# A change to a kernel

A Trainium2 kernel in Tile for eight cores. Each change is traced through the code before it is run; then its result is given, and at the end why.

## The inputs

From the reference program:

~~~python
kernel_name = 'mk_macaron_d1_jaxref_r8_64c3c9'
_drawn_inputs = setup_float32
def setup_float32(seed: int=0):
    np.random.seed(seed)
    _w = jnp.asarray
    def _L0_attn_setup():
        import jax, jax.numpy as jnp
        import numpy as np
        import math
        DIM = 128
        HEADS = 16
        DIM_K = DIM // HEADS
        SEQ = 256
        def _rope_tables(seq_len, dim):
            pos = jnp.arange(seq_len, dtype=jnp.float32)[:, None]
            freqs = jnp.exp(jnp.arange(0, dim, 2, dtype=jnp.float32) * (-math.log(10000.0) / dim))
            ang = pos * freqs
            return (jnp.cos(ang), jnp.sin(ang))
        def _apply_rope(x, cos, sin):
            even = x[..., ::2]
            odd = x[..., 1::2]
            return jnp.concatenate([even * cos - odd * sin, even * sin + odd * cos], axis=-1)
        key = jax.random.key(0)
        ks = jax.random.split(key, 6)
        B, S, D = (2, SEQ, DIM)
        scale = 1.0 / math.sqrt(D)
        return {'x': jax.random.normal(ks[0], (B, S, D), dtype=jnp.float32), 'wq': jax.random.normal(ks[1], (D, D), dtype=jnp.float32) * scale, 'wk': jax.random.normal(ks[2], (D, D), dtype=jnp.float32) * scale, 'wv': jax.random.normal(ks[3], (D, D), dtype=jnp.float32) * scale, 'wo_w': jax.random.normal(ks[4], (D, D), dtype=jnp.float32) * scale, 'wo_b': jax.random.normal(ks[5], (D,), dtype=jnp.float32) * 0.01}
    _L0_attn_in = _L0_attn_setup()
    def _L0_ffn_setup():
        import jax, jax.numpy as jnp
        import numpy as np
        E = 16
        K = 4
        B, S, H, I = (4, 128, 128, 256)
        key = jax.random.key(0)
        k0, k1, k2, k3 = jax.random.split(key, 4)
        scale = 0.02
        return {'hidden_states': jax.random.normal(k0, (B, S, H), jnp.float32), 'router_w': jax.random.normal(k1, (H, E), jnp.float32) * scale, 'router_b': jnp.zeros((E,), jnp.float32), 'w1': jax.random.normal(k2, (E, H, I), jnp.float32) * scale, 'b1': jnp.zeros((E, I), jnp.float32), 'w2': jax.random.normal(k3, (E, I, H), jnp.float32) * scale, 'b2': jnp.zeros((E, H), jnp.float32)}
    _L0_ffn_in = _L0_ffn_setup()
    _d = {'L0_attn_x': _L0_attn_in['x'], 'L0_attn_wq': _L0_attn_in['wq'], 'L0_attn_wk': _L0_attn_in['wk'], 'L0_attn_wv': _L0_attn_in['wv'], 'L0_attn_wo_w': _L0_attn_in['wo_w'], 'L0_attn_wo_b': _L0_attn_in['wo_b'], 'L0_ffn_router_w': _L0_ffn_in['router_w'], 'L0_ffn_router_b': _L0_ffn_in['router_b'], 'L0_ffn_w1': _L0_ffn_in['w1'], 'L0_ffn_b1': _L0_ffn_in['b1'], 'L0_ffn_w2': _L0_ffn_in['w2'], 'L0_ffn_b2': _L0_ffn_in['b2']}
    _x0 = _d['L0_attn_x']
    _d['L0_attn_x'] = jax.random.normal(jax.random.fold_in(jax.random.key(0), 1), (1, 2048, 128), dtype=_x0.dtype)
    del _x0
    return _d
def setup_float32(seed=0):
    import zlib
    import numpy as np
    out = dict(_drawn_inputs(seed))
    spreads = {'L0_ffn_router_b': (0.0, 0.1), 'L0_ffn_b1': (0.0, 0.8), 'L0_ffn_b2': (0.0, 0.1)}
    factors = {'L0_attn_wo_b': 4.698, 'L0_ffn_w1': 2.998, 'L0_ffn_w2': 2.694}
    for name, (base, spread) in spreads.items():
        noise = np.random.default_rng([zlib.crc32(name.encode()), seed]).standard_normal(out[name].shape)
        drawn = base * np.exp(spread * noise) if base else spread * noise
        out[name] = jnp.asarray(drawn.astype(out[name].dtype))
    for name, factor in factors.items():
        out[name] = (out[name] * factor).astype(out[name].dtype)
    return out
def setup_inputs():
    return {k: jnp.asarray(v).astype(jnp.bfloat16) for k, v in setup_float32(0).items()}
~~~

## The kernel

This version passes the check below. Parts that the changes do not touch are left out, as marked.

~~~python
import math
import numpy as np
import concourse.bass as bass
from concourse import mybir
BF = mybir.dt.bfloat16
F32 = mybir.dt.float32
U32 = mybir.dt.uint32
ALU = mybir.AluOpType
ACTF = mybir.ActivationFunctionType
AX = mybir.AxisListType
E, I, H = 16, 256, 128
NH, DK = 16, 8
KC = 128 + NH * 9
LIMIT = 70.0
GROUPS = [list(range(8))]
def input_shard_spec():
    return {"L0_attn_x": (None, ("core_a", "core_b", "hbm"), None)}
def _rope_table():
    pos = np.arange(2048, dtype=np.float32)[:, None]
    freqs = np.exp(np.arange(0, 128, 2, dtype=np.float32) * (-math.log(10000.0) / 128)).astype(np.float32)
    ang = (pos * freqs).astype(np.float32)
    cos, sin = np.cos(ang), np.sin(ang)
# ... lines 23 to 30 left out
def _consts():
    ident = np.eye(128, dtype=np.float32)
    mask = np.zeros((128, 4), np.float32)
    mask[np.arange(128), (np.arange(128) // 8) % 4] = 1.0
    iota = np.tile(np.arange(16, dtype=np.uint32), (128, 4)).view(np.float32)
    return np.concatenate([ident, mask, iota], axis=1)
def kernel(tc, ins, outs):
    nc = tc.nc
    ET = mybir.EngineType
# ... lines 40 to 43 left out
    with ExitStack() as ctx:
        P = ctx.enter_context(tc.sbuf_pool(name="persist", bufs=1))
        W = ctx.enter_context(tc.sbuf_pool(name="work", bufs=2))
        HB = ctx.enter_context(tc.sbuf_pool(name="hid", bufs=8))
        JB = ctx.enter_context(tc.sbuf_pool(name="hidj", bufs=4))
        SM = ctx.enter_context(tc.sbuf_pool(name="small", bufs=4))
        PB = ctx.enter_context(tc.sbuf_pool(name="probs", bufs=4))
        PSP = ctx.enter_context(tc.psum_pool(name="ps", bufs=1))
        count = [0]
        def bank(b, shape, nm, dt=F32):
            count[0] += 1
            return PSP.tile(shape, dt, name=f"{nm}_{count[0]}", offset=2048 * b)
        x_bf = P.tile([128, 2, H], BF, name="x_bf")
        cst = P.tile([128, 196], F32, name="cst")
        ident = cst[:, 0:128]
        maskj = cst[:, 128:132]
        iota4 = cst[:, 132:196].bitcast(U32).rearrange("p (j e) -> p j e", j=4)
        b1p = P.tile([128, I], BF, name="b1p")
        b1T = P.tile([128, 2, E], F32, name="b1T")
        ind = [P.tile([128, 4, 128], BF, name=f"ind{u}") for u in range(4)]
        warm = P.tile([128, 512], BF, name="warm")
        econ = P.tile([128, 3], F32, name="econ")
        nhalf = P.tile([128, 1], F32, name="nhalf")
        w1 = [P.tile([128, 4, I], BF, name=f"w1_{j}") for j in range(4)]
        w2 = [P.tile([128, 4, I], BF, name=f"w2_{j}") for j in range(4)]
        rw = P.tile([128, E], BF, name="rw")
        rwf = P.tile([128, E], F32, name="rwf")
        identb = P.tile([128, 128], BF, name="identb")
        maskT = P.tile([128, 4, 128], BF, name="maskT")
        rb = P.tile([128, E], BF, name="rb")
        b2r = P.tile([16, H], BF, name="b2r")
        wraw = P.tile([128, 4, 128], BF, name="wraw")
        wob = P.tile([128, H], BF, name="wob")
        rope = P.tile([128, 2, 256], F32, name="rope")
# ... lines 78 to 81 left out
        def load_w1(j, eng):
            eng.dma_start(out=w1[j][:], in_=ins["L0_ffn_w1"][4 * j:4 * j + 4, :, :].rearrange("e h i -> h e i"))
        def load_w2(j, eng):
            eng.dma_start(out=w2[j][:], in_=ins["L0_ffn_w2"][4 * j:4 * j + 4, :, :].rearrange("e (p c) h -> p e (c h)", c=2))
        def row(ap, n):
            return ap.rearrange("(o e) -> o e", o=1).broadcast_to([128, n])
# ... lines 88 to 107 left out
        nc.sync.dma_start(out=wob[:], in_=row(ins["L0_attn_wo_b"][:], H))
        def ind_copy(u):
            nc.scalar.copy(out=ind[u][:], in_=ident[:, 4 * u:4 * u + 4].unsqueeze(2).broadcast_to([128, 4, 128]))
        pool_pid = nc.gpsimd.partition_id()
        pool_slot = [(pool_pid + (i + 1)) % 8 for i in range(7)]
        def warm_up(n, b):
            wps = bank(b, [128, 512], "wps")
            for _ in range(n):
                nc.tensor.matmul(wps[:], lhsT=warm[:, 0:128], rhs=warm[:], start=True, stop=True)
        warm_up(6, 7)
        def ln_stats(src):
            st = SM.tile([128, 6], F32, tag="st", name="st")
            nc.vector.bn_stats(out=st[:], in_=src)
            mv = SM.tile([128, 2], F32, tag="mv", name="mv")
            nc.vector.bn_aggr(out=mv[:], in_=st[:])
            rs = SM.tile([128, 1], F32, tag="rs", name="rs")
            ve = SM.tile([128, 1], F32, tag="ve", name="ve")
            nc.vector.tensor_scalar_add(ve[:], mv[:, 1:2], 1e-5)
            nc.gpsimd.tensor_tensor(out=rs[:], in0=ve[:], in1=nhalf[:], op=ALU.pow)
            return mv, rs
        def ln_apply(src, dst, mv, rs):
            nc.vector.tensor_scalar(out=dst, in0=src, scalar1=mv[:, 0:1], scalar2=rs[:], op0=ALU.subtract, op1=ALU.mult)
        class Moe:
            def __init__(self, t, xs, nm, xT, ps, hps, pos, engs, share=(), merge=(4, 1)):
                self.share, self.merge = share, merge
                self.t, self.xs, self.nm = t, xs, f"{nm}{t}"
                self.ps, self.hps, self.pos = ps, hps, pos
                self.xTf_copy, self.c_copy = engs
                self.hT, self.hp, self.po, self.added, self.pooled = {}, {}, {}, 0, False
                self.xT = xT[:, t * 128:(t + 1) * 128]
                self.acc = [P.tile([128, H], F32, name=f"acc{self.nm}_{k}") for k in range(3)]
            def pre(self):
                mv, rs = ln_stats(self.xs)
                yield
                xn = W.tile([128, H], F32, tag="xn", name="xn")
                ln_apply(self.xs, xn[:], mv, rs)
                ch = bank(self.ps, [128, 512], "ch")
                pt, pl, pc, pb = ch[:, 0:128], ch[:, 128:144], ch[0:16, 144:272], ch[:, 272:400]
                nc.tensor.transpose(out=pt, in_=xn[:], identity=ident)
                nc.vector.tensor_copy(out=self.xT, in_=pt)
                xTf = W.tile([128, H], F32, tag="xTf", name="xTf")
                self.xTf_copy(out=xTf[:], in_=pt)
                yield
                nc.tensor.matmul(pl, lhsT=xTf[:], rhs=rwf[:], start=True, stop=True)
                lg = SM.tile([128, E], F32, tag="lg", name="lg")
                nc.vector.tensor_tensor(out=lg[:], in0=pl, in1=rb[:], op=ALU.add)
                for _ in self.weights(lg[:]):
                    pass
                yield
                nc.tensor.transpose(out=pc, in_=self.cw[:], identity=ident)
                cT = SM.tile([16, 128], BF, tag="cT", name="cT")
                self.c_copy(out=cT[:], in_=pc)
                yield
                nc.tensor.matmul(pb, lhsT=cT[:], rhs=b2r[:], start=True, stop=True)
                pbS = W.tile([128, H], F32, tag="pbS", name="pbS")
                self.c_copy(out=pbS[:], in_=pb)
                self.pool_add(pbS)
                yield
            def weights(self, lg):
                v8 = SM.tile([128, 8], F32, tag="v8", name="v8")
                nc.vector.max(out=v8[:], in_=lg)
                z = SM.tile([128, 3], F32, tag="z", name="z")
                nc.vector.tensor_tensor(out=z[:], in0=v8[:, 1:4], in1=v8[:, 0:1].broadcast_to([128, 3]), op=ALU.subtract)
                ez = P.tile([128, 4], F32, name=f"ez{self.nm}")
                nc.gpsimd.memset(ez[:, 0:1], 1.0)
                nc.gpsimd.tensor_tensor(out=ez[:, 1:4], in0=econ[:], in1=z[:], op=ALU.pow)
                i8 = SM.tile([128, 8], U32, tag="i8", name="i8")
                nc.vector.max_index(out=i8[:], in_max=v8[:], in_values=lg)
                eq = SM.tile([128, 4, E], F32, tag="eq", name="eq")
                nc.vector.tensor_tensor(out=eq[:], in0=iota4, in1=i8[:, 0:4].unsqueeze(2).broadcast_to([128, 4, E]), op=ALU.is_equal)
                yield
                ssum = SM.tile([128, 1], F32, tag="ssum", name="ssum")
                nc.vector.tensor_reduce(out=ssum[:], in_=ez[:], axis=AX.X, op=ALU.add)
                eqw = SM.tile([128, 4, E], F32, tag="eqw", name="eqw")
                nc.vector.tensor_tensor(out=eqw[:], in0=eq[:], in1=ez[:].unsqueeze(2).broadcast_to([128, 4, E]), op=ALU.mult)
                ri = SM.tile([128, 1], F32, tag="ri", name="ri")
                nc.vector.reciprocal(out=ri[:], in_=ssum[:])
                em = SM.tile([128, E], F32, tag="em", name="em")
                nc.vector.tensor_reduce(out=em[:], in_=eqw[:].rearrange("p j e -> p e j"), axis=AX.X, op=ALU.add)
                self.cw = P.tile([128, E], F32, name=f"cw{self.nm}")
                nc.vector.tensor_scalar(out=self.cw[:], in0=em[:], scalar1=ri[:], scalar2=0.5, op0=ALU.mult, op1=ALU.mult)
            def bias(self, u):
                hp = bank(self.hps[u], [128, 2, 4, 128], "hp")
                for c in range(2):
                    nc.tensor.matmul(hp[:, c, :, :], lhsT=b1p[:].rearrange("e (p c) -> e c p", c=2)[:, c, :],
                                     rhs=ind[u][:], start=True, stop=True, skip_group_check=True)
                self.hp[u] = hp
            def l1(self, u):
                if u not in self.hp:
                    self.bias(u)
                hp = self.hp.pop(u)
                for c in range(2):
                    for ee in range(4):
                        wt = w1[u][:, ee, :].rearrange("h (p c) -> h c p", c=2)
                        nc.tensor.matmul(hp[:, c, ee, :], lhsT=wt[:, c, :], rhs=self.xT, start=False, stop=True,
                                         skip_group_check=True)
                hT = HB.tile([128, 2, 4, 128], BF, tag="hT", name="hT")
                nc.scalar.activation(out=hT[:].rearrange("p c e n -> p (c e n)"), in_=hp[:].rearrange("p c e n -> p (c e n)"), func=ACTF.Gelu)
                self.hT[u] = [[hT[:, c, ee, :] for c in range(2)] for ee in range(4)]
            def l2(self, u):
                hT = self.hT.pop(u)
                po = bank(self.pos[u], [128, 4, H], "po")
                for ee in range(4):
                    for c in range(2):
                        nc.tensor.matmul(po[:, ee, :], lhsT=hT[ee][c], rhs=w2[u][:, ee, c * 128:(c + 1) * 128],
                                         start=(c == 0), stop=(c == 1))
                self.po[u] = {ee: po[:, ee, :] for ee in range(4)}
            def pool_add(self, what):
                acc = self.acc[2][:]
                nc.gpsimd.tensor_tensor(out=acc, in0=acc if self.pooled else self.xs, in1=what[:], op=ALU.add)
                self.pooled = True
            def by_pool(self, po, cw):
                tmp = W.tile([128, H], F32, tag="tmp", name="tmp")
                nc.scalar.activation(out=tmp[:], in_=po, func=ACTF.Copy, scale=cw)
                self.pool_add(tmp)
            def add(self, u):
                po = self.po.pop(u)
                self.added += 1
                for ee in po:
                    e = 4 * u + ee
                    cw = self.cw[:, e:e + 1]
                    if (u, ee) in self.share:
                        self.by_pool(po[ee], cw)
                        continue
                    acc = self.acc[ee % 2]
                    if self.added == 1 and ee < 2:
                        nc.vector.tensor_scalar(out=acc[:], in0=po[ee], scalar1=cw, scalar2=None, op0=ALU.mult)
                    else:
                        nc.vector.scalar_tensor_tensor(out=acc[:], in0=po[ee], scalar=cw, in1=acc[:],
                                                       op0=ALU.mult, op1=ALU.add)
                    if (self.added, ee) == self.merge:
                        nc.vector.tensor_tensor(out=acc[:], in0=acc[:], in1=self.acc[2][:], op=ALU.add)
            def add_last(self, u, y, other, send):
                po, (a, b, c) = self.po.pop(u), self.acc
                for ee, acc in ((0, a), (1, b), (2, a), (None, b), (3, a)):
                    if ee == 2:
                        other.final_sum(y[0][:])
                        send(0)
                    if ee is None:
                        nc.vector.tensor_tensor(out=b[:], in0=b[:], in1=c[:], op=ALU.add)
                    else:
                        nc.vector.scalar_tensor_tensor(out=acc[:], in0=po[ee], scalar=self.cw[:, 4 * u + ee:4 * u + ee + 1], in1=acc[:],
                                                       op0=ALU.mult, op1=ALU.add)
                self.final(y[1][:])
            def final(self, dst):
                nc.vector.tensor_tensor(out=dst, in0=self.acc[0][:], in1=self.acc[1][:], op=ALU.add)
        w1c = P.tile([128, E, I], BF, name="w1c")
        rwc = P.tile([128, E], BF, name="rwc")
        rw2 = P.tile([128, E], F32, name="rw2")
        xn2 = [P.tile([128, H], F32, name=f"xn2_{t}") for t in range(2)]
        c_dram = nc.dram_tensor("c_scratch", [E, 128], BF, kind="Internal")
        def fold_biases():
            nc.vector.tensor_tensor(out=rw2[:], in0=rwf[:], in1=rwc[:], op=ALU.subtract)
            nc.vector.tensor_copy(out=rw2[0:1, :], in_=rb[0:1, :])
            yield
            for j in range(4):
                for k in range(2):
                    w = w1[j][:, 2 * k:2 * k + 2, :]
                    nc.vector.tensor_tensor(out=w, in0=w, in1=w1c[:, 4 * j + 2 * k:4 * j + 2 * k + 2, :], op=ALU.subtract)
                nc.sync.dma_start(out=w1[j][0:1, :, :], in_=ins["L0_ffn_b1"][4 * j:4 * j + 4, :].rearrange("(o e) i -> o e i", o=1))
                yield
        class Moe2(Moe):
            def pre(self):
                mv, rs = ln_stats(self.xs)
                yield
                xn = xn2[self.t]
                ln_apply(self.xs[:, 1:H], xn[:, 1:H], mv, rs)
                ch = bank(self.ps, [128, 400], "ch")
                pt, pl, pc, pb = ch[:, 0:128], ch[:, 128:144], ch[0:16, 144:272], ch[:, 272:400]
                nc.tensor.transpose(out=pt, in_=xn[:], identity=ident)
                nc.vector.tensor_copy(out=self.xT, in_=pt)
                xTf = W.tile([128, H], F32, tag="xTf", name="xTf")
                self.xTf_copy(out=xTf[:], in_=pt)
                yield
                nc.tensor.matmul(pl, lhsT=xTf[:], rhs=rw2[:], start=True, stop=True)
                yield from self.weights(pl)
                yield
                nc.tensor.transpose(out=pc, in_=self.cw[:], identity=ident)
                self.cT = P.tile([16, 128], BF, name=f"cT2_{self.t}")
                self.c_copy(out=self.cT[:], in_=pc)
                if self.t == 1:
                    yield
                    nc.tensor.matmul(pb, lhsT=self.cT[:], rhs=b2r[:], start=True, stop=True)
                    pbS = W.tile([128, H], F32, tag="pbS", name="pbS")
                    act(out=pbS[:], in_=pb)
                    self.pool_add(pbS)
                else:
                    nc.sync.dma_start(out=c_dram[:, :], in_=self.cT[:])
                    self.cB = P.tile([128, E, 128], BF, name="cB")
                    nc.sync.dma_start(out=self.cB[:], in_=c_dram[:, :].rearrange("(o e) n -> o e n", o=1).broadcast_to([128, E, 128]))
                    yield
            def l1(self, u):
                hp = bank(self.hps[u], [128, 2, 4, 128], "hp")
                for c in range(2):
                    for ee in range(4):
                        wt = w1[u][:, ee, :].rearrange("h (p c) -> h c p", c=2)
                        nc.tensor.matmul(hp[:, c, ee, :], lhsT=wt[:, c, :], rhs=self.xT, start=True, stop=True)
                hT = HB.tile([128, 2, 4, 128], BF, tag="hT", name="hT")
                nc.scalar.activation(out=hT[:].rearrange("p c e n -> p (c e n)"), in_=hp[:].rearrange("p c e n -> p (c e n)"), func=ACTF.Gelu)
                self.hT[u] = hT
            def scale(self, u, eng, parts=range(2)):
                for i in parts:
                    h = self.hT[u][:, i, :, :]
                    eng.tensor_tensor(out=h, in0=h, in1=self.cB[:, 4 * u:4 * u + 4, :], op=ALU.mult)
            def l2_sum(self, u, first=False, last=False, chunks=(0, 1)):
                if first:
                    self.sum = bank(self.pos[0], [128, H], "posum")
                    nc.tensor.matmul(self.sum[:], lhsT=self.cT[:], rhs=b2r[:], start=True, stop=False)
                hT = self.hT[u]
                for c in chunks:
                    for ee in range(4):
                        nc.tensor.matmul(self.sum[:], lhsT=hT[:, c, ee, :], rhs=w2[u][:, ee, c * 128:(c + 1) * 128],
                                         start=False, stop=(last and c == 1 and ee == 3))
            def final_sum(self, dst):
                nc.vector.tensor_tensor(out=dst, in0=self.sum[:], in1=self.xs, op=ALU.add)
            def l2(self, u, shared=False):
                ees = [ee for ee in range(4) if ((u, ee) in self.share) == shared]
                po = bank((self.shared_bank if shared else self.pos)[u], [128, len(ees), H], "po")
                for i, ee in enumerate(ees):
                    for c in range(2):
                        nc.tensor.matmul(po[:, i, :], lhsT=self.hT[u][:, c, ee, :], rhs=w2[u][:, ee, c * 128:(c + 1) * 128],
                                         start=(c == 0), stop=(c == 1))
                    self.po.setdefault(u, {})[ee] = po[:, i, :]
            def add_shared(self, u):
                for ee in range(4):
                    if (u, ee) in self.share:
                        self.by_pool(self.po[u].pop(ee), self.cw[:, 4 * u + ee:4 * u + ee + 1])
        def joint(ms, xT, e, b):
            u, ee = e // 4, e % 4
            hp = bank(b, [128, 2, 256], "hj")
            hT = JB.tile([128, 2, 256], BF, tag="hj", name="hj")
            for c in range(2):
                nc.tensor.matmul(hp[:, c, :], lhsT=w1[u][:, ee, :].rearrange("h (p c) -> h c p", c=2)[:, c, :], rhs=xT[:], start=True, stop=True)
            for c in range(2):
                nc.scalar.activation(out=hT[:, c, :], in_=hp[:, c, :], func=ACTF.Gelu, bias=b1T[:, c, e:e + 1])
            for m in ms:
                m.hT.setdefault(u, []).append([hT[:, c, m.t * 128:(m.t + 1) * 128] for c in range(2)])
        def step(g, n=1):
            for _ in range(n):
                next(g, None)
        wT = P.tile([128, 6, 128], BF, name="wT")
        def prep_bias():
            pw = bank(5, [128, 2, 128], "pw", BF)
            for c in range(2):
                nc.tensor.transpose(out=pw[:, c, :], in_=b1p[:].rearrange("e (p c) -> e c p", c=2)[:, c, :], identity=identb[:])
            nc.scalar.copy(out=b1T[:], in_=pw[:, :, 0:E])
        def prep_weights(b):
            pw = bank(b, [128, 4, 128], "pw", BF)
            for i in range(4):
                nc.tensor.transpose(out=pw[:, i, :], in_=wraw[:, i, :], identity=identb[:])
            yield
            for i in range(2):
                pt = pw[:, i, :].rearrange("p (e two) -> p two e", two=2)
                nc.scalar.copy(out=wT[:, 2 * i, :].rearrange("p (two e) -> p two e", two=2), in_=pt)
                nc.scalar.mul(wT[:, 2 * i + 1, 0:64], pt[:, 1, :], -1.0)
                nc.scalar.copy(out=wT[:, 2 * i + 1, 64:128], in_=pt[:, 0, :])
            nc.scalar.copy(out=wT[:, 4:6, :], in_=pw[:, 2:4, :])
            yield
        x1 = [P.tile([128, H], F32, name=f"x1_{t}") for t in range(2)]
        kv_own = [P.tile([128, KC + 2 * t], BF, name=f"kv_own{t}") for t in range(2)]
        kv_rem = [P.tile([128, 8, KC + 2 * t], BF, name=f"kv_rem{t}") for t in range(2)]
        qmax = P.tile([NH, 1], F32, name="qmax")
        kv_ord = [[P.tile([128, KC], BF, name=f"kv_ord{t}_{i}") for i in range(7)] for t in range(2)]
        qm = [P.tile([128, 4, 128], BF, name=f"qm{t}") for t in range(2)]
        def heads(ap, d):
            return ap.rearrange("p (h d) -> p h d", h=NH)
        qTs = []
        hm = P.tile([128, NH], BF, name="hm")
        with nc.allow_low_precision("0 and 1"):
            nc.vector.tensor_reduce(out=hm[:], in_=heads(ident, 8), axis=AX.X, op=ALU.add)
        def norms(tiles, b, dst):
            sq = W.tile([128, 2, 128], BF, tag="sq", name="sq")
            for i in range(2):
                nc.vector.tensor_tensor(out=sq[:, i, :], in0=tiles[i][:, 0:128], in1=tiles[i][:, 0:128], op=ALU.mult)
            yield
            ps = bank(b, [NH, 256], "norms")
            nc.tensor.matmul(ps[:], lhsT=hm[:], rhs=sq[:].rearrange("p a b -> p (a b)"), start=True, stop=True)
            nc.vector.tensor_reduce(out=dst, in_=ps[:], axis=AX.X, op=ALU.max)
        def qkv(t, cc, qb):
            mv, rs = ln_stats(x1[t][:])
            xn = W.tile([128, H], BF, tag="xnb", name="xnb")
            ln_apply(x1[t][:], xn[:], mv, rs)
            pt = bank(qb[0], [128, 128], "qkvt", BF)[:]
            nc.tensor.transpose(out=pt, in_=xn[:], identity=identb[:])
            xT2 = W.tile([128, H], BF, tag="xT2", name="xT2")
            nc.vector.tensor_copy(out=xT2[:], in_=pt)
            yield
            pk = bank(qb[0], [128, 3, 128], "kps")
            for ab in range(2):
                nc.tensor.matmul(pk[:, ab, :], lhsT=wT[:, 2 + ab, :], rhs=xT2[:], start=True, stop=True)
            nc.tensor.matmul(pk[:, 2, :], lhsT=xT2[:], rhs=wT[:, 4, :], start=True, stop=True)
            t1 = W.tile([128, 2, 128], F32, tag="t1", name="t1")
            nc.vector.tensor_tensor(out=t1[:], in0=pk[:, 0:2, :], in1=rope[:, :, t * 128:(t + 1) * 128], op=ALU.mult)
            nc.vector.tensor_tensor(out=kv_own[t][:, 0:128], in0=t1[:, 0, :], in1=t1[:, 1, :], op=ALU.add)
            (act, dve)[t](out=heads(kv_own[t][:, 128:KC], 9)[:, :, 0:8], in_=heads(pk[:, 2, :], 8))
            def q_mm():
                pq = bank(qb[1], [128, 2, 128], "qps")
                for ab in range(2):
                    nc.tensor.matmul(pq[:, ab, :], lhsT=wT[:, ab, :], rhs=xT2[:], start=True, stop=True)
                return pq
            if t == 1:
                yield from norms([kv_own[0], kv_own[1]], qb[0], kv_own[1][0:NH, KC:KC + 1])
            if qb[1] != qb[0]:
                pq = q_mm()
            recv = cc.sems[t]
            inc = cc.remote_dma_broadcast_einops(kv_rem[t][:], kv_own[t][:], remote_sem=recv, repeat="R p f -> S p R f")
            cc.wait_inc(recv, inc, acquire=[kv_rem[t][:]])
            if qb[1] == qb[0]:
                yield
                pq = q_mm()
            t2 = W.tile([128, 2, 128], F32, tag="t2", name="t2")
            nc.vector.tensor_tensor(out=t2[:], in0=pq[:], in1=rope[:, :, t * 128:(t + 1) * 128], op=ALU.mult)
            qT = W.tile([128, 128], BF, tag="qT", name="qT")
            nc.vector.tensor_tensor(out=qT[:], in0=t2[:, 0, :], in1=t2[:, 1, :], op=ALU.add)
            nc.vector.tensor_tensor(out=qm[t][:], in0=qT[:].unsqueeze(1).broadcast_to([128, 4, 128]), in1=maskT[:], op=ALU.mult)
            qTs.append(qT)
            if t == 1:
                yield from norms(qTs, qb[0], qmax[:])
            yield
        def reorder(t):
            for i in range(7):
                nc.gpsimd.tensor_copy(out=kv_ord[t][i][:], in_=kv_rem[t][:, bass.ds(pool_slot[i], 1), 0:KC].rearrange("p o f -> p (o f)"))
        scale = 1.0 / math.sqrt(DK)
        att = [P.tile([128, H], BF, name=f"att{t}") for t in range(2)]
        x2 = [P.tile([128, H], F32, name=f"x2_{t}") for t in range(2)]
        xw = [P.tile([128, H], F32, name=f"xw_{t}") for t in range(2)]
        class Attn:
            groups, lag = [], []
            sizes = [2, 2] + 40 * [3] + [2, 2]
            turn = 0
            def __init__(self, qt):
                self.qt = qt
                self.pv = bank(3 + qt, [128, NH, 9], "pv")
                self.n = 0
            def feed(self, src):
                for g in range(4):
                    Attn.groups.append((self, src, g, self.n == 0, self.n == 63))
                    self.n += 1
                while Attn.turn < len(Attn.sizes) and len(Attn.groups) >= Attn.sizes[Attn.turn]:
                    Attn.score_tile()
            @staticmethod
            def score_tile():
# ... lines 450 to 456 left out
                pr = PB.tile([128, 12, 128], BF, tag="pr", name="pr")
                nc.scalar.activation(out=pr[:, 0:4 * n, :], in_=sc[:].rearrange("p a b c -> p (a b) c"), func=ACTF.Exp, scale=scale)
                def pv():
                    for i, (at, src, g, first, last) in enumerate(now):
                        for hh in range(4):
                            nc.tensor.matmul(at.pv[:, 4 * g + hh, :], lhsT=pr[:, 4 * i + hh, :], rhs=heads(src[:, 128:KC], 9)[:, 4 * g + hh, :],
                                             start=(first and hh == 0), stop=(last and hh == 3), skip_group_check=True)
# ... lines 464 to 467 left out
            def drain():
                while Attn.lag:
                    Attn.lag.pop(0)()
        FB = ctx.enter_context(tc.sbuf_pool(name="fallback", bufs=1))
        def safe_heads():
            kmax = FB.tile([NH, 1], F32, name="kmax")
            nc.vector.tensor_reduce(out=kmax[:], in_=kv_rem[1][0:NH, :, KC:KC + 1], axis=AX.XY, op=ALU.max)
            ok = FB.tile([NH, 1], F32, name="ok")
            nc.vector.tensor_scalar(out=ok[:], in0=kmax[:], scalar1=qmax[:], scalar2=(LIMIT / scale) ** 2, op0=ALU.mult, op1=ALU.is_lt)
            ones = FB.tile([NH, 128], F32, name="ones")
# ... lines 478 to 481 left out
            safe = FB.tile([128, 1], mybir.dt.int32, name="safe")
# ... lines 483 to 486 left out
        unsafe = FB.tile([128, 1], U32, name="unsafe")
        att_max = [FB.tile([128, H], BF, name=f"att_max{t}") for t in range(2)]
        q_dram = nc.dram_tensor("q_scratch", [2, 128, 128], BF, kind="Internal")
        k_dram = nc.dram_tensor("k_scratch", [128, 16, 128], BF, kind="Internal")
        w_dram = nc.dram_tensor("w_scratch", [128, 128], BF, kind="Internal")
        wo1 = P.tile([128, 128], BF, name="wo1")
        v_dram = nc.dram_tensor("v_scratch", [128, 16, 128], BF, kind="Internal")
        def fallback(srcs):
            dma = nc.sync.dma_start
            qn = []
            with nc.allow_non_contiguous_dma("a transpose through DRAM"):
                for t in range(2):
                    dma(out=q_dram[t, :, :], in_=qTs[t][:])
                    qb = FB.tile([128, 128], BF, name=f"fqb{t}")
                    dma(out=qb[:], in_=q_dram[t, :, :].rearrange("d q -> q d"))
                    qn.append(FB.tile([128, 128], F32, name=f"fq{t}"))
                    nc.vector.tensor_copy(out=qn[t][:], in_=qb[:])
                for i, src in enumerate(srcs):
                    dma(out=k_dram[:, i, :], in_=src[:, 0:128])
                    vc = FB.tile([128, 128], BF, tag="fvc", name="fvc")
                    nc.vector.tensor_copy(out=heads(vc[:], 8), in_=heads(src[:, 128:KC], 9)[:, :, 0:8])
                    dma(out=v_dram[:, i, :].rearrange("d k -> k d"), in_=vc[:])
            for h in range(NH):
                def row_bc(dram, d, out):
                    dma(out=out, in_=dram[8 * h + d:8 * h + d + 1, :, :].rearrange("o i k -> o (i k)").broadcast_to([128, 2048]))
                k_bc = FB.tile([128, 8, 2048], BF, tag="fbck", name="fbck")
                for d in range(8):
                    row_bc(k_dram, d, k_bc[:, d, :])
                for t in range(2):
                    sc = FB.tile([128, 2048], F32, tag="fsc", name="fsc")
# ... lines 517 to 522 left out
                    mx = FB.tile([128, 1], F32, tag="fmx", name="fmx")
# ... lines 524 to 527 left out
                    o = FB.tile([128, 10], F32, tag="fo", name="fo")
                    nc.vector.tensor_reduce(out=o[:, 8:9], in_=pr[:], axis=AX.X, op=ALU.add)
                    for d in range(8):
                        v_bc = FB.tile([128, 2048], BF, tag="fbcv", name="fbcv")
                        row_bc(v_dram, d, v_bc[:])
                        w = FB.tile([128, 2048], F32, tag="fw", name="fw")
# ... lines 534 to 538 left out
            bc = FB.tile([128, 128, 128], BF, tag="fbck", name="fbcw")
            dma(out=bc[:].rearrange("p a b -> p (a b)"), in_=w_dram[:, :].rearrange("(o d) e -> o (d e)", o=1).broadcast_to([128, 128 * 128]))
            am = FB.tile([128, H], F32, name="fam")
# ... lines 542 to 546 left out
        def post(qt, at):
            pv = at.pv
            rc = SM.tile([128, NH], F32, tag="rc", name="rc")
# ... lines 550 to 557 left out
            aT = W.tile([128, H], BF, tag="aT", name="aT")
# ... lines 559 to 563 left out
        ctx.enter_context(tc.manual_schedule(engines={ET.PE, ET.Activation, ET.Pool, ET.SP}))
        act, dve = nc.scalar.copy, nc.vector.tensor_copy
        xT = P.tile([128, 256], BF, name="xT_a")
        mA = Moe(0, x_bf[:, 0, :], "a", xT, 6, (0, 2, 4), (4, 5, 4, 6), (act, act), share=((1, 3), (2, 3)))
        mB = Moe(1, x_bf[:, 1, :], "a", xT, 7, (0, 2, 0), (3, 2, 7, 4), (act, dve))
        gA, gB = mA.pre(), mB.pre()
        both = (mA, mB)
        ind_copy(0)
        step(gA)
        step(gB)
        prep_bias()
        ind_copy(1)
        nc.scalar.copy(out=rwf[:], in_=rw[:])
        ind_copy(2)
        ind_copy(3)
        nc.gpsimd.tensor_copy(out=maskT[:], in_=maskj.unsqueeze(2).broadcast_to([128, 4, 128]))
        mA.bias(0)
        step(gA)
        step(gB)
        mA.l1(0)
        step(gA)
        mA.bias(1)
        mA.l1(1)
        step(gB)
        for t in range(2):
            nc.gpsimd.memset(kv_own[t][:, 128:], 1.0)
        for t in range(2):
            nc.gpsimd.memset(att_max[t][:], 0.0)
        for t in range(2):
            nc.gpsimd.memset(xn2[t][:, 0:1], 1.0)
        mA.l1(2)
        joint(both, xT, 12, 0)
        step(gA)
        joint(both, xT, 13, 1)
        joint(both, xT, 14, 2)
        joint(both, xT, 15, 3)
        mA.l2(0)
        mA.add(0)
        mA.l2(1)
        step(gA)
        mA.add(1)
        mB.l1(0)
        mA.l2(2)
        mA.add(2)
        step(gB)
        mA.l2(3)
        mA.add(3)
        mA.final(x1[0][:])
        mB.l1(1)
        step(gB)
        pw = prep_weights(5)
        step(pw)
        step(pw)
        mB.l1(2)
        with tc.collective(replica_groups=GROUPS, shared_outs=[kv_rem[0][:], kv_rem[1][:]], sems=2) as cc:
            qA, qB = qkv(0, cc, (6, 7)), qkv(1, cc, (4, 4))
            mB.l2(3)
            mB.l2(0)
            step(qA)
            mB.l2(1)
            step(qA)
            a0 = Attn(0)
            a0.feed(kv_own[0])
            mB.add(3)
            mB.l2(2)
            for u in (0, 1, 2):
                mB.add(u)
            reorder(0)
            mB.final(x1[1][:])
            for i in range(7):
                a0.feed(kv_ord[0][i])
                if i > 1:
                    step(qB)
            reorder(1)
# ... lines 638 to 659 left out
        xT = P.tile([128, 256], BF, name="xT_b")
        mA = Moe2(0, x2[0][:], "b", xT, 3, (2, 0, 5, 2), (7,), (dve, dve))
        mB = Moe2(1, x2[1][:], "b", xT, 4, (0, 2, 5, 0), (3, 2, 5, 0), (dve, act), share=((1, 2), (1, 3), (2, 3)))
        mB.shared_bank = (None, 6, 3)
        def rest(m, t, at):
            yield from post(t, at)
            for n, _ in enumerate(m.pre()):
                yield
# ... lines 668 to 674 left out
        for _ in rA:
# ... lines 676 to 678 left out
        y = [P.tile([128, H], BF, name=f"y{t}") for t in range(2)]
        yall = P.tile([128, 8, 2, H], BF, name="yall")
        ctx.enter_context(tc.manual_schedule(engines={ET.DVE}))
        with tc.collective(replica_groups=GROUPS, shared_outs=[yall[:]], sems=2) as cc:
            def send(t):
                inc = cc.remote_dma_broadcast_einops(yall[:, :, t, :], y[t][:], remote_sem=cc.sems[t], repeat="R p f -> S p R f")
                cc.wait_inc(cc.sems[t], inc, acquire=[yall[:, :, t, :]])
            pool, vec = nc.gpsimd, nc.vector
            step(rB)
# ... lines 688 to 730 left out
~~~

## The check

Each version is built for the chip and then run in the instruction-level simulator with its race detector on. The run must end, and the outputs must be finite and agree with the reference within bounds. A version can fail by a data race, a semaphore race, a deadlock, NaN or inf, wrong values, a read of memory that it has not written, or a refusal by the build. The simulator fills memory that was never written with NaN and refuses most reads of bytes that still belong to an earlier tile. Tile gives a tile its slot at its first write; tiles of one tag take their slots in the order in which the code first writes them, while other ready work may be reordered; a deadlock over slots is found when the kernel is built.

## Change 1, to the kernel above

~~~diff
--- before.py
+++ after.py
@@ -45,7 +45,6 @@
         P = ctx.enter_context(tc.sbuf_pool(name="persist", bufs=1))
         W = ctx.enter_context(tc.sbuf_pool(name="work", bufs=2))
         HB = ctx.enter_context(tc.sbuf_pool(name="hid", bufs=8))
-        JB = ctx.enter_context(tc.sbuf_pool(name="hidj", bufs=4))
         SM = ctx.enter_context(tc.sbuf_pool(name="small", bufs=4))
         PB = ctx.enter_context(tc.sbuf_pool(name="probs", bufs=4))
         PSP = ctx.enter_context(tc.psum_pool(name="ps", bufs=1))
@@ -59,7 +58,6 @@
         maskj = cst[:, 128:132]
         iota4 = cst[:, 132:196].bitcast(U32).rearrange("p (j e) -> p j e", j=4)
         b1p = P.tile([128, I], BF, name="b1p")
-        b1T = P.tile([128, 2, E], F32, name="b1T")
         ind = [P.tile([128, 4, 128], BF, name=f"ind{u}") for u in range(4)]
         warm = P.tile([128, 512], BF, name="warm")
         econ = P.tile([128, 3], F32, name="econ")
@@ -128,8 +126,8 @@
         def ln_apply(src, dst, mv, rs):
             nc.vector.tensor_scalar(out=dst, in0=src, scalar1=mv[:, 0:1], scalar2=rs[:], op0=ALU.subtract, op1=ALU.mult)
         class Moe:
-            def __init__(self, t, xs, nm, xT, ps, hps, pos, engs, share=(), merge=(4, 1)):
-                self.share, self.merge = share, merge
+            def __init__(self, t, xs, nm, xT, ps, hps, pos, engs, share=()):
+                self.share = share
                 self.t, self.xs, self.nm = t, xs, f"{nm}{t}"
                 self.ps, self.hps, self.pos = ps, hps, pos
                 self.xTf_copy, self.c_copy = engs
@@ -141,6 +139,7 @@
                 yield
                 xn = W.tile([128, H], F32, tag="xn", name="xn")
                 ln_apply(self.xs, xn[:], mv, rs)
+                yield
                 ch = bank(self.ps, [128, 512], "ch")
                 pt, pl, pc, pb = ch[:, 0:128], ch[:, 128:144], ch[0:16, 144:272], ch[:, 272:400]
                 nc.tensor.transpose(out=pt, in_=xn[:], identity=ident)
@@ -151,8 +150,7 @@
                 nc.tensor.matmul(pl, lhsT=xTf[:], rhs=rwf[:], start=True, stop=True)
                 lg = SM.tile([128, E], F32, tag="lg", name="lg")
                 nc.vector.tensor_tensor(out=lg[:], in0=pl, in1=rb[:], op=ALU.add)
-                for _ in self.weights(lg[:]):
-                    pass
+                yield from self.weights(lg[:])
                 yield
                 nc.tensor.transpose(out=pc, in_=self.cw[:], identity=ident)
                 cT = SM.tile([16, 128], BF, tag="cT", name="cT")
@@ -203,13 +201,13 @@
                                          skip_group_check=True)
                 hT = HB.tile([128, 2, 4, 128], BF, tag="hT", name="hT")
                 nc.scalar.activation(out=hT[:].rearrange("p c e n -> p (c e n)"), in_=hp[:].rearrange("p c e n -> p (c e n)"), func=ACTF.Gelu)
-                self.hT[u] = [[hT[:, c, ee, :] for c in range(2)] for ee in range(4)]
+                self.hT[u] = hT
             def l2(self, u):
                 hT = self.hT.pop(u)
                 po = bank(self.pos[u], [128, 4, H], "po")
                 for ee in range(4):
                     for c in range(2):
-                        nc.tensor.matmul(po[:, ee, :], lhsT=hT[ee][c], rhs=w2[u][:, ee, c * 128:(c + 1) * 128],
+                        nc.tensor.matmul(po[:, ee, :], lhsT=hT[:, c, ee, :], rhs=w2[u][:, ee, c * 128:(c + 1) * 128],
                                          start=(c == 0), stop=(c == 1))
                 self.po[u] = {ee: po[:, ee, :] for ee in range(4)}
             def pool_add(self, what):
@@ -220,23 +218,27 @@
                 tmp = W.tile([128, H], F32, tag="tmp", name="tmp")
                 nc.scalar.activation(out=tmp[:], in_=po, func=ACTF.Copy, scale=cw)
                 self.pool_add(tmp)
-            def add(self, u):
-                po = self.po.pop(u)
-                self.added += 1
-                for ee in po:
-                    e = 4 * u + ee
+            def add(self, u, ees=range(4)):
+                po = self.po[u]
+                for ee in ees:
+                    if ee not in po:
+                        continue
+                    p, e = po.pop(ee), 4 * u + ee
                     cw = self.cw[:, e:e + 1]
                     if (u, ee) in self.share:
-                        self.by_pool(po[ee], cw)
+                        self.by_pool(p, cw)
                         continue
-                    acc = self.acc[ee % 2]
-                    if self.added == 1 and ee < 2:
-                        nc.vector.tensor_scalar(out=acc[:], in0=po[ee], scalar1=cw, scalar2=None, op0=ALU.mult)
+                    acc = self.acc[self.added % 2]
+                    if self.added < 2:
+                        nc.vector.tensor_scalar(out=acc[:], in0=p, scalar1=cw, scalar2=None, op0=ALU.mult)
                     else:
-                        nc.vector.scalar_tensor_tensor(out=acc[:], in0=po[ee], scalar=cw, in1=acc[:],
+                        nc.vector.scalar_tensor_tensor(out=acc[:], in0=p, scalar=cw, in1=acc[:],
                                                        op0=ALU.mult, op1=ALU.add)
-                    if (self.added, ee) == self.merge:
-                        nc.vector.tensor_tensor(out=acc[:], in0=acc[:], in1=self.acc[2][:], op=ALU.add)
+                    self.added += 1
+            def merge(self):
+                acc = self.acc[self.added % 2]
+                nc.vector.tensor_tensor(out=acc[:], in0=acc[:], in1=self.acc[2][:], op=ALU.add)
+                self.added += 1
             def add_last(self, u, y, other, send):
                 po, (a, b, c) = self.po.pop(u), self.acc
                 for ee, acc in ((0, a), (1, b), (2, a), (None, b), (3, a)):
@@ -332,37 +334,24 @@
                 for ee in range(4):
                     if (u, ee) in self.share:
                         self.by_pool(self.po[u].pop(ee), self.cw[:, 4 * u + ee:4 * u + ee + 1])
-        def joint(ms, xT, e, b):
-            u, ee = e // 4, e % 4
-            hp = bank(b, [128, 2, 256], "hj")
-            hT = JB.tile([128, 2, 256], BF, tag="hj", name="hj")
-            for c in range(2):
-                nc.tensor.matmul(hp[:, c, :], lhsT=w1[u][:, ee, :].rearrange("h (p c) -> h c p", c=2)[:, c, :], rhs=xT[:], start=True, stop=True)
-            for c in range(2):
-                nc.scalar.activation(out=hT[:, c, :], in_=hp[:, c, :], func=ACTF.Gelu, bias=b1T[:, c, e:e + 1])
-            for m in ms:
-                m.hT.setdefault(u, []).append([hT[:, c, m.t * 128:(m.t + 1) * 128] for c in range(2)])
         def step(g, n=1):
             for _ in range(n):
                 next(g, None)
         wT = P.tile([128, 6, 128], BF, name="wT")
-        def prep_bias():
-            pw = bank(5, [128, 2, 128], "pw", BF)
-            for c in range(2):
-                nc.tensor.transpose(out=pw[:, c, :], in_=b1p[:].rearrange("e (p c) -> e c p", c=2)[:, c, :], identity=identb[:])
-            nc.scalar.copy(out=b1T[:], in_=pw[:, :, 0:E])
         def prep_weights(b):
             pw = bank(b, [128, 4, 128], "pw", BF)
             for i in range(4):
                 nc.tensor.transpose(out=pw[:, i, :], in_=wraw[:, i, :], identity=identb[:])
-            yield
             for i in range(2):
                 pt = pw[:, i, :].rearrange("p (e two) -> p two e", two=2)
-                nc.scalar.copy(out=wT[:, 2 * i, :].rearrange("p (two e) -> p two e", two=2), in_=pt)
-                nc.scalar.mul(wT[:, 2 * i + 1, 0:64], pt[:, 1, :], -1.0)
-                nc.scalar.copy(out=wT[:, 2 * i + 1, 64:128], in_=pt[:, 0, :])
-            nc.scalar.copy(out=wT[:, 4:6, :], in_=pw[:, 2:4, :])
-            yield
+                copy = (act, dve)[i]
+                copy(out=wT[:, 2 * i, :].rearrange("p (two e) -> p two e", two=2), in_=pt)
+                if i:
+                    nc.vector.tensor_scalar(out=wT[:, 2 * i + 1, 0:64], in0=pt[:, 1, :], scalar1=-1.0, scalar2=None, op0=ALU.mult)
+                else:
+                    nc.scalar.mul(wT[:, 2 * i + 1, 0:64], pt[:, 1, :], -1.0)
+                copy(out=wT[:, 2 * i + 1, 64:128], in_=pt[:, 0, :])
+            nc.vector.tensor_copy(out=wT[:, 4:6, :], in_=pw[:, 2:4, :])
         x1 = [P.tile([128, H], F32, name=f"x1_{t}") for t in range(2)]
         kv_own = [P.tile([128, KC + 2 * t], BF, name=f"kv_own{t}") for t in range(2)]
         kv_rem = [P.tile([128, 8, KC + 2 * t], BF, name=f"kv_rem{t}") for t in range(2)]
@@ -385,6 +374,7 @@
             nc.vector.tensor_reduce(out=dst, in_=ps[:], axis=AX.X, op=ALU.max)
         def qkv(t, cc, qb):
             mv, rs = ln_stats(x1[t][:])
+            yield
             xn = W.tile([128, H], BF, tag="xnb", name="xnb")
             ln_apply(x1[t][:], xn[:], mv, rs)
             pt = bank(qb[0], [128, 128], "qkvt", BF)[:]
@@ -395,20 +385,20 @@
             pk = bank(qb[0], [128, 3, 128], "kps")
             for ab in range(2):
                 nc.tensor.matmul(pk[:, ab, :], lhsT=wT[:, 2 + ab, :], rhs=xT2[:], start=True, stop=True)
+            def q_mm():
+                pq = bank(qb[1], [128, 2, 128], "qps")
+                for ab in range(2):
+                    nc.tensor.matmul(pq[:, ab, :], lhsT=wT[:, ab, :], rhs=xT2[:], start=True, stop=True)
+                return pq
+            if qb[1] != qb[0]:
+                pq = q_mm()
             nc.tensor.matmul(pk[:, 2, :], lhsT=xT2[:], rhs=wT[:, 4, :], start=True, stop=True)
             t1 = W.tile([128, 2, 128], F32, tag="t1", name="t1")
             nc.vector.tensor_tensor(out=t1[:], in0=pk[:, 0:2, :], in1=rope[:, :, t * 128:(t + 1) * 128], op=ALU.mult)
             nc.vector.tensor_tensor(out=kv_own[t][:, 0:128], in0=t1[:, 0, :], in1=t1[:, 1, :], op=ALU.add)
             (act, dve)[t](out=heads(kv_own[t][:, 128:KC], 9)[:, :, 0:8], in_=heads(pk[:, 2, :], 8))
-            def q_mm():
-                pq = bank(qb[1], [128, 2, 128], "qps")
-                for ab in range(2):
-                    nc.tensor.matmul(pq[:, ab, :], lhsT=wT[:, ab, :], rhs=xT2[:], start=True, stop=True)
-                return pq
             if t == 1:
                 yield from norms([kv_own[0], kv_own[1]], qb[0], kv_own[1][0:NH, KC:KC + 1])
-            if qb[1] != qb[0]:
-                pq = q_mm()
             recv = cc.sems[t]
             inc = cc.remote_dma_broadcast_einops(kv_rem[t][:], kv_own[t][:], remote_sem=recv, repeat="R p f -> S p R f")
             cc.wait_inc(recv, inc, acquire=[kv_rem[t][:]])
@@ -562,79 +552,82 @@
             nc.vector.tensor_tensor(out=x2[qt][:], in0=po, in1=xw[qt][:], op=ALU.add)
             yield
         ctx.enter_context(tc.manual_schedule(engines={ET.PE, ET.Activation, ET.Pool, ET.SP}))
-        act, dve = nc.scalar.copy, nc.vector.tensor_copy
+        act, dve, pcopy = nc.scalar.copy, nc.vector.tensor_copy, nc.gpsimd.tensor_copy
         xT = P.tile([128, 256], BF, name="xT_a")
-        mA = Moe(0, x_bf[:, 0, :], "a", xT, 6, (0, 2, 4), (4, 5, 4, 6), (act, act), share=((1, 3), (2, 3)))
-        mB = Moe(1, x_bf[:, 1, :], "a", xT, 7, (0, 2, 0), (3, 2, 7, 4), (act, dve))
+        mA = Moe(0, x_bf[:, 0, :], "a", xT, 6, (0, 2, 4, 0), (7, 3, 7, 6), (act, act), share=((0, 3), (1, 3), (2, 3)))
+        mB = Moe(1, x_bf[:, 1, :], "a", xT, 2, (4, 0, 4, 0), (7, 3, 4, 2), (act, dve))
         gA, gB = mA.pre(), mB.pre()
-        both = (mA, mB)
-        ind_copy(0)
-        step(gA)
-        step(gB)
-        prep_bias()
-        ind_copy(1)
-        nc.scalar.copy(out=rwf[:], in_=rw[:])
-        ind_copy(2)
-        ind_copy(3)
-        nc.gpsimd.tensor_copy(out=maskT[:], in_=maskj.unsqueeze(2).broadcast_to([128, 4, 128]))
-        mA.bias(0)
-        step(gA)
-        step(gB)
-        mA.l1(0)
-        step(gA)
-        mA.bias(1)
-        mA.l1(1)
-        step(gB)
-        for t in range(2):
-            nc.gpsimd.memset(kv_own[t][:, 128:], 1.0)
-        for t in range(2):
-            nc.gpsimd.memset(att_max[t][:], 0.0)
-        for t in range(2):
-            nc.gpsimd.memset(xn2[t][:, 0:1], 1.0)
-        mA.l1(2)
-        joint(both, xT, 12, 0)
-        step(gA)
-        joint(both, xT, 13, 1)
-        joint(both, xT, 14, 2)
-        joint(both, xT, 15, 3)
-        mA.l2(0)
-        mA.add(0)
-        mA.l2(1)
-        step(gA)
-        mA.add(1)
-        mB.l1(0)
-        mA.l2(2)
-        mA.add(2)
-        step(gB)
-        mA.l2(3)
-        mA.add(3)
-        mA.final(x1[0][:])
-        mB.l1(1)
-        step(gB)
-        pw = prep_weights(5)
-        step(pw)
-        step(pw)
-        mB.l1(2)
-        with tc.collective(replica_groups=GROUPS, shared_outs=[kv_rem[0][:], kv_rem[1][:]], sems=2) as cc:
-            qA, qB = qkv(0, cc, (6, 7)), qkv(1, cc, (4, 4))
-            mB.l2(3)
-            mB.l2(0)
-            step(qA)
-            mB.l2(1)
-            step(qA)
-            a0 = Attn(0)
-            a0.feed(kv_own[0])
-            mB.add(3)
-            mB.l2(2)
-            for u in (0, 1, 2):
-                mB.add(u)
-            reorder(0)
-            mB.final(x1[1][:])
-            for i in range(7):
-                a0.feed(kv_ord[0][i])
-                if i > 1:
+        with tc.manual_schedule(engines={ET.DVE}):
+            ind_copy(0)
+            step(gA)
+            step(gB)
+            ind_copy(1)
+            nc.scalar.copy(out=rwf[:], in_=rw[:])
+            for u in (2, 3):
+                pcopy(out=ind[u][:], in_=ident[:, 4 * u:4 * u + 4].unsqueeze(2).broadcast_to([128, 4, 128]))
+            mA.bias(0)
+            step(gA)
+            step(gB)
+            step(gA)
+            mA.bias(1)
+            prep_weights(7)
+            mA.l1(0)
+            mA.bias(2)
+            step(gA)
+            mA.l1(1)
+            mA.l1(2)
+            step(gA)
+            pcopy(out=maskT[:], in_=maskj.unsqueeze(2).broadcast_to([128, 4, 128]))
+            mA.l2(0)
+            step(gB)
+            mA.add(0, (0, 1, 2))
+            mA.l1(3)
+            step(gA)
+            mA.l2(1)
+            mA.add(0)
+            mA.add(1, (0, 1, 2))
+            mB.l1(0)
+            step(gA)
+            mA.add(1)
+            mA.l2(2)
+            mA.add(2)
+            mA.l2(3)
+            mA.add(3)
+            mA.merge()
+            for t in range(2):
+                nc.gpsimd.memset(kv_own[t][:, 128:], 1.0)
+            mA.final(x1[0][:])
+            with tc.collective(replica_groups=GROUPS, shared_outs=[kv_rem[0][:], kv_rem[1][:]], sems=2) as cc:
+                qA, qB = qkv(0, cc, (6, 5)), qkv(1, cc, (4, 4))
+                mB.l1(1)
+                mB.l2(0)
+                step(qA)
+                step(gB)
+                mB.l1(2)
+                step(qA)
+                mB.l2(1)
+                step(gB)
+                mB.l1(3)
+                step(qA)
+                mB.l2(2)
+                a0 = Attn(0)
+                a0.feed(kv_own[0])
+                step(gB)
+                for t in range(2):
+                    nc.gpsimd.memset(att_max[t][:], 0.0)
+                for t in range(2):
+                    nc.gpsimd.memset(xn2[t][:, 0:1], 1.0)
+                step(gB)
+                mB.l2(3)
+                for u in (1, 0, 2, 3):
+                    mB.add(u)
+                mB.merge()
+                reorder(0)
+                mB.final(x1[1][:])
+                for i in range(7):
+                    a0.feed(kv_ord[0][i])
                     step(qB)
-            reorder(1)
+                reorder(1)
         nc.gpsimd.tensor_copy(out=wo1[:], in_=wT[:, 5, :])
         nc.gpsimd.memset(w1c[:, 0, 0:1], 0.0)
         nc.sync.dma_start(out=w1c[:], in_=ins["L0_ffn_w1"][:, 0, :].rearrange("(o e) i -> o e i", o=1).broadcast_to([128, E, I]))
~~~

### Trace

1. The hunks in order.
 - `JB` and `b1T` go.
 - `merge` changes from an attribute to a method.
 - `Moe.pre` gains a `yield` before its transpose and passes on the yield of `weights`.
 - `hT[u]` becomes the tile itself, and `l2` indexes `hT[:, c, ee, :]`.
 - `add` takes `ees`, pops single entries and counts terms.
 - `joint` and `prep_bias` go. `prep_weights` is a plain function, split over Activation and DVE.
 - `qkv` gains a `yield` after its statistics, and `q_mm` moves earlier.
 - The driver gets new banks, `pcopy`, an inner manual schedule for DVE and a new order.

2. Removed names. `b1T` was written only by `prep_bias` and read only by `joint`, and both are gone. `JB` served `joint` alone, and `both` has no printed use left. No constructor passes `merge=`, and no attribute now hides the method. Do omitted lines use these names? The printed lines show no such use.

3. Steps of `gA`. The yields of `pre` now fall after: 1 statistics, 2 `xn`, 3 transpose with `xT` and `xTf`, 4 logits and the first half of `weights`, 5 `cw`, 6 `cT`, 7 `pbS` with `pool_add`. The driver calls `step(gA)` seven times. The third precedes `mA.l1(0)`, so `xT` is written. The fifth precedes `mA.add(0, (0, 1, 2))`, so `cw` exists. The seventh precedes `mA.merge()`. The order holds.

4. Steps of `gB`. Two calls come early, and the third precedes `mB.l1(0)`, which reads `mB.xT`. Four more lie in the collective, the last before `mB.l2(3)`. The total is seven, and `cw` is ready before the loop `for u in (1, 0, 2, 3)`.

5. Steps of `qA` and `qB`. `qA` yields after its statistics, after `xT2`, and at the end, and three calls cover that, so `qm[0]` and the send precede `a0.feed(kv_own[0])`. `qB` yields after: statistics; `xT2`; the first `sq`; the send; the second `sq`; the reduction into `qmax`. That is six, and the loop calls seven times with `next(g, None)`. `reorder(1)` therefore comes after the send of `kv_own[1]`.

6. Banks of `mA`. An `hp` takes two banks, a `po` one.
 - `bias(0)` takes 0-1, `ch` 6, `bias(1)` 2-3, `pw` 7, `bias(2)` 4-5.
 - `l2(0)` takes 7 after the copies of `pw`. B's `ch` takes 2 after the Gelu of unit 1.
 - `l1(3)` takes 0-1 again. `l2(1)` takes 3, beside B's `ch` in 2.
 - `l2(2)` takes 7 after the second `add(0)`. `l2(3)` takes 6 after step 7 of `gA`.
 
 Each new tile is first written after the last access of its predecessor in program order, so this part has no cycle.

7. Banks of `mB`. `l1(0)` takes 4-5, `l1(1)` 0-1, `l2(0)` 7 after `mA.add(2)`, `l1(2)` 4-5. `qkvt` and `kps` take 6 after `mA.add(3)`. `l2(1)` takes 3 after `mA.add(1)`, `l1(3)` 0-1, `qps` 5 after the Gelu of unit 2, `l2(2)` 4. `l2(3)` takes 2 after B's seventh step released `ch`. `qB` uses 4 only after `mB.add(2)`. None overlaps a live tile.

8. The first `feed`. At that point the `po` tiles of `mB` in 7, 3 and 4 are live, and `ch` in 2. `self.pv = bank(3 + qt, ...)` takes bank 3, still owned by `po[1]`. Is `pv` first written before `mB.add(1)`? If it is, PE waits for DVE, whose queue must first do the `cT` copy (`c_copy` is `dve`), which needs the `pc` transpose later on PE: a cycle. Four groups with sizes 2, 2 give two score tiles, and their `pv` calls go through `Attn.lag`. The lag depth and the banks of `sc` are in the omitted part of `score_tile`. A lag of two keeps `pv` out of this feed, and four `pr` buffers allow it. Score tiles in 0-1 and 5-6 would avoid every live bank. The question stays open on printed lines, with nothing that shows a failure.

9. Accumulation in `hp`. `bias` writes each bank with one `start=True` matmul of 512 columns, then `l1` adds with `start=False`. The Trainium skill's PSUM page says the first matmul clears the written bits of the whole bank on the quadrants it covers. Does another group start in that bank between the two? For `mA` units 0, 1 and 2 the matmuls between go to banks 6, 7 and other pairs. The sums survive.

10. Term counting. `mA.add(0, (0, 1, 2))` sees `added` 0, 1, 2: it initialises `acc[0]`, then `acc[1]`, then accumulates into `acc[0]`. The later `add(0)` finds only ee=3, which is shared: `by_pool` starts `acc[2]` from `xs`. `add(1)` later pops ee=3 likewise. After units 0 to 3, `added` is 13, and `merge` adds `acc[2]` to `acc[1]`. `mB` has 16 terms, and `merge` takes `acc[0]`; its `acc[2]` holds `xs` plus `pbS` from step 7. Each expert counts once.

11. `Moe2` through the inherited `add`. The old merge `(4, 1)` needed four `add` calls. `add_last` handles one unit of `mB` with its own merge, so three calls never fired it. `Moe2.l2` fills `self.po[u]`, `add_shared` pops from it, and the new `add` skips missing entries. `add_last` still pops the whole unit. Both accumulators are initialised by the first two terms.

12. Operands and producers. `pcopy` for `ind[2]`, `ind[3]` and `maskT` reads and writes SBUF only, so Pool is legal. The DVE copies and `tensor_scalar` in `prep_weights` read bf16 from PSUM into SBUF, which the Trainium skill's PSUM page permits at element alignment. Activation and DVE both read bank 7; one tensor's same-bank accesses by two engines are serialised. `kv_own` is set to 1.0 on Pool before `qkv` writes it, and `xn2` before `Moe2` runs.

13. Rotating slots. `HB` has eight slots: the first layer writes eight `hT` tiles, and the next eight come after all first-layer `l2` calls. `tmp` in `W` has two slots for the first layer's three uses, and each Pool add is in program order ahead of the next need. `qT` has two tiles for two slots. None of these closes a loop under in-order DVE.

14. Weighing. The generator counts, banks, terms and slots agree with the printed code. The riskiest new access is `po[1]` in bank 3 under in-order DVE, met by `pv`; the line that defers it is the call through `Attn.lag`, whose depth is not printed. A deadlock there is the main alternative. The forecast is a pass.

Verdict before the run: it passes the check (chance of passing: 77 in 100).

### Result

The version passed the check.

## Why change 1 passed

A near version deadlocked:

~~~text
concourse.bass_interp.DeadlockException: Deadlock detected!
Tile po_22_558 (needed by I-559, InstMatmult from kernel.py::210) is waiting for a slot of tag 'offset=4096 bytes=2048 bufs=1 align_bytes=32' of pool 'ps' (bufs=1); all of that tag's slots are held by ch_8_351.
If the tiles on a line above must be live at the same time, raise bufs= for their tag or give some of them another tag.
If tiles on the same bytes must be live at the same time, give one of them other bytes, for example with offset= or a larger ring window.
Core 0, ins I-560, InstMatmult from kernel.py::210 deadlocked waiting for instruction I-559, InstMatmult from kernel.py::210 to start in instruction I-560
[cut]
~~~

From that version to this one:

~~~diff
--- before.py
+++ after.py
@@ -556,5 +556,5 @@
         xT = P.tile([128, 256], BF, name="xT_a")
         mA = Moe(0, x_bf[:, 0, :], "a", xT, 6, (0, 2, 4, 0), (7, 3, 7, 6), (act, act), share=((0, 3), (1, 3), (2, 3)))
-        mB = Moe(1, x_bf[:, 1, :], "a", xT, 2, (4, 0, 4, 0), (7, 3, 2, 4), (act, dve))
+        mB = Moe(1, x_bf[:, 1, :], "a", xT, 2, (4, 0, 4, 0), (7, 3, 4, 2), (act, dve))
         gA, gB = mA.pre(), mB.pre()
         with tc.manual_schedule(engines={ET.DVE}):
@@ -618,6 +618,6 @@
                 for t in range(2):
                     nc.gpsimd.memset(xn2[t][:, 0:1], 1.0)
+                step(gB)
                 mB.l2(3)
-                step(gB)
                 for u in (1, 0, 2, 3):
                     mB.add(u)
~~~

The near version broke at bank 2. `mB` is built with `xT, 2, (4, 0, 4, 0), (7, 3, 4, 2)`, so B's `ch` and the output of `mB.l2(3)` share it, and the pool has `bufs=1`. `ch` is live until the seventh `gB` step, which writes and copies `pb`. PE runs in the written order under `manual_schedule`, so no matmul into another bank-2 tile may stand between the first write of `ch`, in the third `gB` step, and that seventh step. The last `step(gB)` stands directly before `mB.l2(3)`, and `mB.l2(2)`, issued after only five steps, goes to bank 4, free since the Gelu of unit 2.

The near version had `(7, 3, 2, 4)`. Recounting `bank` calls gives `ch_8` as B's `ch` and `po_22` as `mB.l2(2)`. The message has `po_22` waiting at `offset=4096`, bank 2, for the slot held by `ch_8`, at the matmul in `l2`. The `pc` transpose and `pb` matmul that would finish `ch` were behind it on PE. With unit 3 moved to bank 2, the move of `step(gB)` is needed too: in the old order `mB.l2(3)` would wait on the same tile (not run). The rule comes from the message (one slot for that tag) and the code's order.

On a chip. No chip run of this version is shown, and a pass in the simulator leaves that open.

The trace in hindsight. The forecast was right. Step 7 decided it: "`l2(3)` takes 2 after B's seventh step released `ch`" states the order that the near version broke, there with `l2(2)` in bank 2 after only five steps, and step 4 supplies the count. The recounts agree: seven `gA` and `gB` steps, six `qB` yields, 13 and 16 terms, eight `hT` tiles.

Step 14 ranked `pv` in bank 3 as riskiest. That rests on the omitted part of `score_tile`, as does the lag depth in step 8; step 11's count of three `add` calls rests on the omitted second-layer driver. The pass settles that no deadlock arises there in this order.

To carry over. When a change reassigns PSUM banks under a manual PE order, find for each new tile the last access to the bank's earlier tile and check that it is issued first; a tile made inside a generator, such as `ch`, stays live until the last step that accesses it.
